# Layer-0 softmax normalisation on the Vector engine regrouped into smaller steps, with module constants tidied

A Trainium2 kernel in raw Bass, reviewed for correctness before it was run.

## The reference

~~~python
import numpy as np
import jax
import jax.numpy as jnp
def _softmax(x, axis=-1):
    return jax.nn.softmax(x, axis=axis)
def _gelu(x):
    return jax.nn.gelu(x, approximate=True)
def _silu(x):
    return jax.nn.silu(x)
def _sigmoid(x):
    return jax.nn.sigmoid(x)
def _layernorm(x, axis=-1, eps=1e-05):
    m = jnp.mean(x, axis=axis, keepdims=True)
    v = jnp.var(x, axis=axis, keepdims=True)
    return (x - m) / jnp.sqrt(v + eps)
def _scatter_add(tgt, idx, src, axis=0):
    return tgt.at[idx].add(src)
def _segment_sum(src, seg, n):
    return jax.ops.segment_sum(src, seg, n)
kernel_name = 'mk_cond_resid_d4_seqx_r8_c7121c'
def setup_inputs(seed: int=0):
    np.random.seed(seed)
    _w = jnp.asarray
    def _rec_inputs():
        import jax
        import jax.numpy as jnp
        _rk = jax.random.key(seed)
        x = 7.22e-05 + 1 * jax.random.normal(jax.random.fold_in(_rk, 1), (16, 128, 256), jnp.float32)
        _lenS = 128 - jax.random.randint(jax.random.fold_in(_rk, 7), (16,), 0, max(1, 128 // 4) + 1, jnp.int32)
        _lenS2 = 128 - jax.random.randint(jax.random.fold_in(_rk, 8), (16,), 0, max(1, 128 // 4) + 1, jnp.int32)
        cond_2048 = jax.random.bernoulli(jax.random.fold_in(_rk, 11), 0.8975, (16, 256)).astype(jnp.float32)
        return (x, cond_2048)
    x, cond_2048 = _rec_inputs()
    def _L0_cond_setup():
        import jax, jax.numpy as jnp
        import numpy as np
        import math
        D_MODEL = 128
        NUM_HEAD = 16
        NEG_INF = -1e+30
        key = jax.random.key(seed)
        k_x, k_m, k_q, k_k, k_v = jax.random.split(key, 5)
        B, C, T = (4, D_MODEL, 256)
        x = jax.random.normal(k_x, (B, C, T), dtype=jnp.float32)
        mask = (jax.random.uniform(k_m, (B, T)) < 0.9).astype(jnp.float32)
        limit = math.sqrt(6.0 / (C + C))
        Wq = jax.random.uniform(k_q, (C, C), minval=-limit, maxval=limit, dtype=jnp.float32)
        Wk = jax.random.uniform(k_k, (C, C), minval=-limit, maxval=limit, dtype=jnp.float32)
        Wv = jax.random.uniform(k_v, (C, C), minval=-limit, maxval=limit, dtype=jnp.float32)
        b = jnp.zeros((1,), dtype=jnp.float32)
        return {'x': x, 'mask': mask, 'Wq': Wq, 'Wk': Wk, 'Wv': Wv, 'b': b}
    _L0_cond_all = _L0_cond_setup()
    _L0_cond_in = {k: v for k, v in _L0_cond_all.items() if k in ('Wq', 'Wk', 'Wv', 'b')}
    del _L0_cond_all
    def _L1_cond_setup():
        import jax, jax.numpy as jnp
        import numpy as np
        HEADS = 16
        EPS = 1e-06
        def _rms_norm(x, g):
            xf = x.astype(jnp.float32)
            y = xf * jax.lax.rsqrt(jnp.mean(xf * xf, axis=-1, keepdims=True) + EPS)
            return y.astype(x.dtype) * g
        key = jax.random.key(seed)
        ks = jax.random.split(key, 6)
        b, n, dim, emb_dim = (4, 256, 256, 256)
        d_head = dim // HEADS
        return {'x': jax.random.normal(ks[0], (b, n, dim), jnp.float32), 'emb': jax.random.normal(ks[1], (b, 1, emb_dim), jnp.float32), 'W_emb': jax.random.normal(ks[2], (emb_dim, 2 * dim), jnp.float32) * emb_dim ** (-0.5), 'b_emb': jnp.zeros((2 * dim,), jnp.float32), 'g_norm': jnp.ones((dim,), jnp.float32), 'W_qkv': jax.random.normal(ks[3], (dim, 3 * dim), jnp.float32) * dim ** (-0.5), 'g_q': jnp.ones((d_head,), jnp.float32), 'g_k': jnp.ones((d_head,), jnp.float32), 'W_out': jax.random.normal(ks[4], (dim, dim), jnp.float32) * dim ** (-0.5)}
    _L1_cond_all = _L1_cond_setup()
    _L1_cond_in = {k: v for k, v in _L1_cond_all.items() if k in ('W_emb', 'b_emb', 'g_norm', 'W_qkv', 'g_q', 'g_k', 'W_out')}
    del _L1_cond_all
    def _L2_cond_setup():
        import jax, jax.numpy as jnp
        import numpy as np
        DIM = 256
        H = 16
        DH = 128
        INNER = H * DH
        MLP = 4 * DIM
        B, T = (2, 256)
        EPS = 1e-06
        def _ln(x):
            mu = jnp.mean(x, axis=-1, keepdims=True)
            var = jnp.var(x, axis=-1, keepdims=True)
            return (x - mu) * jax.lax.rsqrt(var + EPS)
        key = jax.random.key(seed)
        ks = jax.random.split(key, 12)
        s = 0.02
        return {'x': jax.random.normal(ks[0], (B, T, DIM), jnp.float32), 'timestep_embed': jax.random.normal(ks[1], (B, DIM), jnp.float32), 'ada_w': jax.random.normal(ks[2], (DIM, 6 * DIM), jnp.float32) * s, 'ada_b': jnp.zeros((6 * DIM,), jnp.float32), 'qkv_w': jax.random.normal(ks[3], (DIM, 3 * INNER), jnp.float32) * s, 'qkv_b': jnp.zeros((3 * INNER,), jnp.float32), 'out_w': jax.random.normal(ks[4], (INNER, DIM), jnp.float32) * s, 'out_b': jnp.zeros((DIM,), jnp.float32), 'ffn_w1': jax.random.normal(ks[5], (DIM, MLP), jnp.float32) * s, 'ffn_b1': jnp.zeros((MLP,), jnp.float32), 'ffn_w2': jax.random.normal(ks[6], (MLP, DIM), jnp.float32) * s, 'ffn_b2': jnp.zeros((DIM,), jnp.float32)}
    _L2_cond_all = _L2_cond_setup()
    _L2_cond_in = {k: v for k, v in _L2_cond_all.items() if k in ('ada_w', 'ada_b', 'qkv_w', 'qkv_b', 'out_w', 'out_b', 'ffn_w1', 'ffn_b1', 'ffn_w2', 'ffn_b2')}
    del _L2_cond_all
    def _L3_cond_setup():
        import jax, jax.numpy as jnp
        import numpy as np
        B, T, D = (16, 128, 256)
        key = jax.random.key(seed)
        k0, k1, k2, k3 = jax.random.split(key, 4)
        scale = 1.0 / np.sqrt(D)
        return {'initial_state': jax.random.normal(k0, (B, D), jnp.float32), 'inputs': jax.random.normal(k1, (B, T, D), jnp.float32), 'W_ih': jax.random.normal(k2, (D, 3 * D), jnp.float32) * scale, 'W_hh': jax.random.normal(k3, (D, 3 * D), jnp.float32) * scale, 'b_ih': jnp.zeros((3 * D,), jnp.float32), 'b_hh': jnp.zeros((3 * D,), jnp.float32)}
    _L3_cond_all = _L3_cond_setup()
    _L3_cond_in = {k: v for k, v in _L3_cond_all.items() if k in ('W_ih', 'W_hh', 'b_ih', 'b_hh')}
    del _L3_cond_all
    return {'x': x, 'cond_2048': cond_2048, 'L0_cond_Wq': _L0_cond_in['Wq'], 'L0_cond_Wk': _L0_cond_in['Wk'], 'L0_cond_Wv': _L0_cond_in['Wv'], 'L0_cond_b': _L0_cond_in['b'], 'L1_cond_W_emb': _L1_cond_in['W_emb'], 'L1_cond_b_emb': _L1_cond_in['b_emb'], 'L1_cond_g_norm': _L1_cond_in['g_norm'], 'L1_cond_W_qkv': _L1_cond_in['W_qkv'], 'L1_cond_g_q': _L1_cond_in['g_q'], 'L1_cond_g_k': _L1_cond_in['g_k'], 'L1_cond_W_out': _L1_cond_in['W_out'], 'L2_cond_ada_w': _L2_cond_in['ada_w'], 'L2_cond_ada_b': _L2_cond_in['ada_b'], 'L2_cond_qkv_w': _L2_cond_in['qkv_w'], 'L2_cond_qkv_b': _L2_cond_in['qkv_b'], 'L2_cond_out_w': _L2_cond_in['out_w'], 'L2_cond_out_b': _L2_cond_in['out_b'], 'L2_cond_ffn_w1': _L2_cond_in['ffn_w1'], 'L2_cond_ffn_b1': _L2_cond_in['ffn_b1'], 'L2_cond_ffn_w2': _L2_cond_in['ffn_w2'], 'L2_cond_ffn_b2': _L2_cond_in['ffn_b2'], 'L3_cond_W_ih': _L3_cond_in['W_ih'], 'L3_cond_W_hh': _L3_cond_in['W_hh'], 'L3_cond_b_ih': _L3_cond_in['b_ih'], 'L3_cond_b_hh': _L3_cond_in['b_hh']}
def reference(x, cond_2048, L0_cond_Wq, L0_cond_Wk, L0_cond_Wv, L0_cond_b, L1_cond_W_emb, L1_cond_b_emb, L1_cond_g_norm, L1_cond_W_qkv, L1_cond_g_q, L1_cond_g_k, L1_cond_W_out, L2_cond_ada_w, L2_cond_ada_b, L2_cond_qkv_w, L2_cond_qkv_b, L2_cond_out_w, L2_cond_out_b, L2_cond_ffn_w1, L2_cond_ffn_b1, L2_cond_ffn_w2, L2_cond_ffn_b2, L3_cond_W_ih, L3_cond_W_hh, L3_cond_b_ih, L3_cond_b_hh):
    import jax
    import jax.numpy as jnp
    def _L0_cond_ref(x, mask, Wq, Wk, Wv, b):
        import jax, jax.numpy as jnp
        import numpy as np
        import math
        D_MODEL = 128
        NUM_HEAD = 16
        NEG_INF = -1e+30
        B, C, T = x.shape
        H = NUM_HEAD
        Dh = C // H
        def proj(W):
            y = jnp.einsum('oc,bct->bto', W, x)
            return y.reshape(B, T, H, Dh).transpose(0, 2, 1, 3)
        Q, K, V = (proj(Wq), proj(Wk), proj(Wv))
        att = jnp.einsum('bhqd,bhkd->bhqk', Q, K) * (1.0 / math.sqrt(Dh))
        att = att + b[0]
        m = mask[:, None, None, :]
        att = att * m + (1.0 - m) * NEG_INF
        att = jax.nn.softmax(att, axis=-1)
        y = jnp.einsum('bhqk,bhkd->bhqd', att, V)
        y = y.transpose(0, 2, 1, 3).reshape(B, T, C)
        return y.transpose(0, 2, 1)
    def _L1_cond_ref(x, emb, W_emb, b_emb, g_norm, W_qkv, g_q, g_k, W_out):
        import jax, jax.numpy as jnp
        import numpy as np
        HEADS = 16
        EPS = 1e-06
        def _rms_norm(x, g):
            xf = x.astype(jnp.float32)
            y = xf * jax.lax.rsqrt(jnp.mean(xf * xf, axis=-1, keepdims=True) + EPS)
            return y.astype(x.dtype) * g
        b, n, dim = x.shape
        h = HEADS
        d = dim // h
        scale_shift = emb @ W_emb + b_emb
        scale, shift = jnp.split(scale_shift, 2, axis=-1)
        xn = _rms_norm(x, g_norm) * (1.0 + scale) + shift
        qkv = xn @ W_qkv
        qkv = qkv.reshape(b, n, 3, h, d)
        q, k, v = jnp.moveaxis(qkv, 2, 0)
        q = jnp.swapaxes(q, 1, 2)
        k = jnp.swapaxes(k, 1, 2)
        v = jnp.swapaxes(v, 1, 2)
        q = _rms_norm(q, g_q)
        k = _rms_norm(k, g_k)
        logits = jnp.einsum('bhqd,bhkd->bhqk', q, k) * d ** (-0.5)
        attn = jax.nn.softmax(logits, axis=-1)
        o = jnp.einsum('bhqk,bhkd->bhqd', attn, v)
        o = jnp.swapaxes(o, 1, 2).reshape(b, n, dim)
        return o + o @ W_out
    def _L2_cond_ref(x, timestep_embed, ada_w, ada_b, qkv_w, qkv_b, out_w, out_b, ffn_w1, ffn_b1, ffn_w2, ffn_b2):
        import jax, jax.numpy as jnp
        import numpy as np
        DIM = 256
        H = 16
        DH = 128
        INNER = H * DH
        MLP = 4 * DIM
        B, T = (2, 256)
        EPS = 1e-06
        def _ln(x):
            mu = jnp.mean(x, axis=-1, keepdims=True)
            var = jnp.var(x, axis=-1, keepdims=True)
            return (x - mu) * jax.lax.rsqrt(var + EPS)
        Bc, Tc, D = x.shape
        ada = (timestep_embed @ ada_w + ada_b)[:, None, :]
        shift1, scale1, gate1, shift2, scale2, gate2 = jnp.split(ada, 6, axis=-1)
        x1 = _ln(x) * (1.0 + scale1) + shift1
        qkv = (x1 @ qkv_w + qkv_b).reshape(Bc, Tc, 3, H, DH)
        q, k, v = (qkv[:, :, 0], qkv[:, :, 1], qkv[:, :, 2])
        scale = DH ** (-0.5)
        attn = jnp.einsum('bthd,bshd->bhts', q, k) * scale
        attn = jax.nn.softmax(attn, axis=-1)
        attn_out = jnp.einsum('bhts,bshd->bthd', attn, v).reshape(Bc, Tc, INNER)
        attn_out = attn_out @ out_w + out_b
        x = x + gate1 * attn_out
        x2 = _ln(x) * (1.0 + scale2) + shift2
        h = jax.nn.gelu(x2 @ ffn_w1 + ffn_b1, approximate=False)
        x = x + gate2 * (h @ ffn_w2 + ffn_b2)
        return x
    def _L3_cond_ref(initial_state, inputs, W_ih, W_hh, b_ih, b_hh):
        import jax, jax.numpy as jnp
        import numpy as np
        B, T, D = (16, 128, 256)
        def cell(h, x):
            gi = x @ W_ih + b_ih
            gh = h @ W_hh + b_hh
            i_r, i_z, i_n = jnp.split(gi, 3, axis=-1)
            h_r, h_z, h_n = jnp.split(gh, 3, axis=-1)
            r = jax.nn.sigmoid(i_r + h_r)
            z = jax.nn.sigmoid(i_z + h_z)
            n = jnp.tanh(i_n + r * h_n)
            h_new = (1.0 - z) * n + z * h
            return (h_new, h_new)
        xs = jnp.swapaxes(inputs, 0, 1)
        _, hs = jax.lax.scan(cell, initial_state, xs)
        return jnp.swapaxes(hs, 0, 1)
    x = x + _L0_cond_ref(x, cond_2048, L0_cond_Wq, L0_cond_Wk, L0_cond_Wv, L0_cond_b)
    x = x + _L1_cond_ref(x, cond_2048[:, None, :], L1_cond_W_emb, L1_cond_b_emb, L1_cond_g_norm, L1_cond_W_qkv, L1_cond_g_q, L1_cond_g_k, L1_cond_W_out)
    x = x + _L2_cond_ref(x, cond_2048, L2_cond_ada_w, L2_cond_ada_b, L2_cond_qkv_w, L2_cond_qkv_b, L2_cond_out_w, L2_cond_out_b, L2_cond_ffn_w1, L2_cond_ffn_b1, L2_cond_ffn_w2, L2_cond_ffn_b2)
    x = x + _L3_cond_ref(cond_2048, x, L3_cond_W_ih, L3_cond_W_hh, L3_cond_b_ih, L3_cond_b_hh)
    return x
_drawn_inputs = setup_inputs
def setup_inputs(seed=0):
    import zlib
    import numpy as np
    out = dict(_drawn_inputs(seed))
    spreads = {'L1_cond_b_emb': (0.0, 0.1),
     'L1_cond_g_norm': (1.0, 0.2),
     'L1_cond_g_q': (1.0, 0.539),
     'L1_cond_g_k': (1.0, 0.6),
     'L2_cond_ada_b': (0.0, 0.726),
     'L2_cond_qkv_b': (0.0, 0.8),
     'L2_cond_out_b': (0.0, 0.8),
     'L2_cond_ffn_b1': (0.0, 0.8),
     'L2_cond_ffn_b2': (0.0, 0.8),
     'L3_cond_b_ih': (0.0, 0.793),
     'L3_cond_b_hh': (0.0, 2.0)}
    factors = {'L2_cond_ffn_w1': 4.866, 'L2_cond_ffn_w2': 4.614}
    for name, (base, spread) in spreads.items():
        noise = np.random.default_rng([zlib.crc32(name.encode()), seed]).standard_normal(out[name].shape)
        drawn = base * np.exp(spread * noise) if base else spread * noise
        out[name] = jnp.asarray(drawn.astype(out[name].dtype))
    for name, factor in factors.items():
        out[name] = (out[name] * factor).astype(out[name].dtype)
    return out
~~~

## The kernel before

This version passed the check below.

Parts that the change does not touch are left out, as marked.

~~~python
from contextlib import ExitStack
import concourse.bass as bass
import numpy as np
from concourse import mybir
ALU = mybir.AluOpType
ACT = mybir.ActivationFunctionType
AX = mybir.AxisListType
F32 = mybir.dt.float32
BF16 = mybir.dt.bfloat16
P = 128
B, N, D = 16, 128, 256
KT = D // P
H = 16
NEG = -1e30
NPART = 3
DH0 = N // H
TERMS = NPART * NPART * DH0
ROWS0 = TERMS + NPART
PAIRS = H // 2
ORDER0 = [4 * (n % 4) + n // 4 for n in range(H)]
VBLK = 160
DH1 = D // H
G1 = 4
EPS = 1e-6
DH2 = 128
INNER = H * DH2
MLP = 4 * D
SCALE2 = float(DH2) ** -0.5
G2 = H // 4
GATES = 3 * KT
UNROLL = 8
IDLE = 3
def carry(eng, m):
    eng.sem_inc(m.passed, 1)
class Chain:
    def __init__(self, eng, sem, base=0):
        self.eng, self.sem, self.base, self.n = eng, sem, base, 0
    def link(self, ins):
        self.n += 1
        ins.then_inc(self.sem, 1)
        self.eng.wait_ge(self.sem, self.base + self.n)
def program(nc, a, out):
    with ExitStack() as ctx:
        def sb(name, shape, dt=F32):
            return ctx.enter_context(nc.sbuf_tensor(name, shape, dt))
        def sem(name):
            return ctx.enter_context(nc.semaphore(name))
        m = Mem()
        m.ps = ctx.enter_context(nc.psum_tensor("ps", [P, 8, 512], F32))
        m.X = sb("X", [P, B, D])
        m.ident = sb("ident", [P, P])
        m.identb = sb("identb", [P, P], BF16)
        m.condT = sb("condT", [P, KT, B])
        m.mod1 = sb("mod1", [P, 2 * KT, B])
        m.ada = sb("ada", [P, 6 * KT, B])
        m.A1 = sb("A1", [P, KT, B])
        m.gb = sb("gb", [P, 2 * KT, B])
        m.nhalf = sb("nhalf", [P, 2 * H])
        m.w_qkv1 = sb("w_qkv1", [P, KT, 3 * D])
        m.w_out1 = sb("w_out1", [P, KT, D])
# ... lines 61 to 70 left out
        m.bih, m.bhh = m.cols[:, 344:350], m.cols[:, 352:358]
        m.small_loaded = sem("small_loaded")
        m.passed = sem("passed")
        m.dma_x = sem("x_loaded")
# ... lines 75 to 130 left out
def cond_products(nc, pe, m, bank):
    w_emb, ada_w, _ = cond_views(m)
    pe.wait_ge(m.cond_loaded, 16 * 8)
    for w, n, c0 in ((w_emb, 4, 0), (ada_w, 12, 4)):
        for c in range(n):
            for k in range(KT):
                mm = nc.tensor.matmul(m.ps[:, bank, (c0 + c) * B:(c0 + c + 1) * B], w[:, k, c * P:(c + 1) * P],
                                      m.condT[:, k, :], start=(k == 0), stop=(k == KT - 1))
    mm.then_inc(m.cond_ps, 1)
def cond_vectors(nc, dve, m, bank):
# ... lines 141 to 145 left out
    dve.wait_ge(m.cond_loaded, 16 * 8)
    mp = m.ps[:, bank, 0:256].rearrange("p (c b) -> p c b", b=B)
    c.link(nc.vector.tensor_tensor(m.mod1[:], mp[:, 0:4], bc(b_emb), ALU.add))
    c.link(nc.vector.tensor_tensor(m.ada[:], mp[:, 4:16], bc(ada_b), ALU.add))
# ... lines 150 to 160 left out
def load_l1(sp, a, m):
# ... lines 162 to 164 left out
    for g in range(8):
        r = slice(DH1 * g, DH1 * (g + 1))
        sp.dma_start(m.gq[r, :], a["L1_cond_g_q"].unsqueeze(1)).then_inc(m.small_loaded, 16)
        sp.dma_start(m.gk[r, :], a["L1_cond_g_k"].unsqueeze(1)).then_inc(m.small_loaded, 16)
    for n, dst in (("L2_cond_qkv_b", m.bq), ("L2_cond_ffn_b1", m.b1), ("L3_cond_b_ih", m.bih), ("L3_cond_b_hh", m.bhh)):
        sp.dma_start(dst, a["col_" + n]).then_inc(m.small_loaded, 16)
def phase_l0(nc, a, m, sem):
    stacks = m.big[:].rearrange("p (s n) -> p s n", s=3)
# ... lines 173 to 183 left out
    yraw = w.take(2 * D)
    rinv = w.take(D)
    yn = w.take(D)
    sqx = w.take(D)
# ... lines 188 to 192 left out
    MC = 2 * H // 2
# ... lines 194 to 197 left out
    scratch = nc.dram_tensor("qk_scratch", [2, 2, NPART, DH0, H, D], BF16, kind="Internal").ap()
    bias_d = nc.dram_tensor("bias_scratch", [B, NPART, D], BF16, kind="Internal").ap()
# ... lines 200 to 202 left out
    (w_loaded, bias_split, bias_stored, qk_proj, qk_evac, v_proj, v_evac, parts_ready, scr_written,
     by_query, nmax_s, mstep, mparts_s, mturned, mrow_s, by_key, exp_s, pv_s, yraw_s, selected, rinv_s, normed,
     x1_s, gstep, ones_s, b_loaded, vstep, squared, pstep) = [sem(n) for n in names]
    xs_loaded = [sem(f"l0_xs_loaded{u}") for u in range(2)]
# ... lines 207 to 209 left out
    LOADS = 16 * (NPART + 2)
    ROWSB = ROWS0 + NPART
    A_BANK, S_BANK, Y_BANK, J_BANK = 0, 2, 6, 7
    exists = lambda c: not (type(c) is int and c >= B)
    before = lambda c: type(c) is int and c < 0
    def bodies(eng, body):
        body(0)
# ... lines 217 to 220 left out
    with nc.Block() as block:
# ... lines 222 to 288 left out
        def _(pe):
# ... lines 290 to 312 left out
            def scores_by_query(c, u, n):
# ... lines 314 to 317 left out
                for q in range(2):
                    mm = nc.tensor.matmul(m.ps[:, A_BANK + n % 2, q * D:(q + 1) * D], q_st[0:ROWS0, u, n, q * P:(q + 1) * P],
                                          k_st[0:ROWS0, u, n], start=True, stop=True)
                mm.then_inc(by_query, 1)
            def turn_max(c, f):
# ... lines 323 to 325 left out
                elif not (type(c) is int and c == 0):
                    pe.wait_ge(v_evac, c + 1)
                mm = nc.tensor.matmul(m.ps[0:NPART * MC, J_BANK, 0:P], mparts[:, f].rearrange("p a c -> p (a c)"), m.identb[:],
                                      start=True, stop=True)
                mm.then_inc(mturned, 1)
            def scores_by_key(c, u, p):
# ... lines 332 to 335 left out
                for s in range(2):
                    for k in range(2):
                        mm = nc.tensor.matmul(m.ps[:, S_BANK + 2 * (p % 2) + s, k * D:(k + 1) * D],
                                              k_st[0:ROWSB, u, 2 * p + s, k * P:(k + 1) * P], q_st[0:ROWSB, u, 2 * p + s],
                                              start=True, stop=True)
                mm.then_inc(by_key, 1)
            def pv(c, u, g, k):
# ... lines 343 to 347 left out
                for j in range(4):
                    mm = nc.tensor.matmul(m.ps[32 * j:32 * j + 32, Y_BANK, (g // 2) * D:(g // 2 + 1) * D],
                                          vz[:, u, k, 4 * g + j], prob[:, 2 * (g % 2) + j // 2, j % 2, k],
                                          start=(g % 2 == 0 and k == 0), stop=(g % 2 == 1 and k == 1),
# ... lines 352 to 354 left out
            def select(c):
# ... lines 356 to 359 left out
                for e in range(2):
                    for g in range(2):
                        mm = nc.tensor.matmul(m.ps[:, J_BANK, e * D:(e + 1) * D], sel[:, e, g], yraw[:, g * D:(g + 1) * D],
                                              start=(g == 0), stop=(g == 1))
                mm.then_inc(selected, 1)
# ... lines 365 to 376 left out
            def body(i):
                for u in range(2):
                    b = 2 * i + u
                    for p in range(PAIRS):
# ... lines 381 to 384 left out
                        if p == 5 and exists(b + 1):
                            turn_max(b + 1, 0)
                        if p < 2 and not before(b - 1):
                            pv(b - 1, 1 - u, 3, p)
                        if p >= 2:
# ... lines 390 to 394 left out
                        if p == 1:
                            turn_max(b, 1)
                        if p == 2 and not before(b - 1):
                            select(b - 1)
                        if p == 3 and exists(b + 1):
# ... lines 400 to 407 left out
        def _(act):
            def exps(c, p):
# ... lines 410 to 412 left out
                s = S_BANK + 2 * (p % 2)
                nc.scalar.activation(prob[:, p % 4].rearrange("p s k t -> p s (k t)"), m.ps[:, s:s + 2], ACT.Exp).then_inc(exp_s, 1)
            def copy_max(c, f):
                act.wait_ge(mturned, 2 * c + f + 1)
                if not (type(c) is int and c == 0):
                    act.wait_ge(max_loaded[f], 16 * c)
                nc.scalar.activation(mrow[0:NPART * MC, f], m.ps[0:NPART * MC, J_BANK, 0:P], ACT.Copy).then_inc(mrow_s, 1)
            def load_max(c, u, f):
                act.wait_ge(mrow_s, 2 * c + f + 1)
# ... lines 422 to 424 left out
            def copy_y(c):
                act.wait_ge(pv_s, 4 * c + 4)
                if not (type(c) is int and c == 0):
                    act.wait_ge(selected, c)
                nc.scalar.activation(yraw, m.ps[:, Y_BANK], ACT.Copy).then_inc(yraw_s, 1)
            def square(c):
                act.wait_ge(x1_s, c + 1)
# ... lines 432 to 437 left out
            def body(i):
                for u in range(2):
                    b = 2 * i + u
                    for p in range(PAIRS):
                        exps(b, p)
                        if p == 1 and not before(b - 1):
                            copy_y(b - 1)
                        if p == 1:
                            copy_max(b, 1)
                            load_max(b, u, 1)
                        if p == 5 and exists(b + 1):
                            copy_max(b + 1, 0)
                            load_max(b + 1, 1 - u, 0)
                        if p == 6 and not before(b - 1):
                            square(b - 1)
            bodies(act, body)
# ... lines 454 to 456 left out
        def _(dve):
# ... lines 458 to 473 left out
            def evac_qk(c, u):
                dve.wait_ge(qk_proj, c + 1)
                if not (type(c) is int and c == 0):
                    dve.wait_ge(parts_ready, c)
                nc.vector.tensor_copy(qk[:, 0:D], m.ps[:, J_BANK, 0:D])
                nc.vector.scalar_tensor_tensor(out=qk[:, D:2 * D], in0=m.ps[:, J_BANK, D:2 * D], scalar=SCALE0,
                                               in1=mask[:, u], op0=ALU.mult, op1=ALU.mult).then_inc(qk_evac, 1)
            def evac_v(c, u):
                dve.wait_ge(v_proj, c + 1)
                if not (type(c) is int and c < 2):
                    dve.wait_ge(pv_s, 4 * (c - 1))
                dst = vz[:, u].rearrange("p k (g r j) c -> p (k g) r j c", r=2, j=4)
                src = m.ps[:, J_BANK, 0:D].rearrange("p (a r j d) -> p a r j d", a=4, r=2, j=4)
                for r in range(2):
                    ins = nc.vector.tensor_copy(dst[:, :, r, :, 16 * r:16 * r + 8], src[:, :, r])
                ins.then_inc(v_evac, 1)
            def maxes(c, n):
                dve.wait_ge(by_query, H * c + n + 1)
                nc.vector.tensor_reduce(nmax[:, n // 8, 2 * (n % 8):2 * (n % 8) + 2],
                                        m.ps[:, A_BANK + n % 2].rearrange("p (q t) -> p q t", q=2), AX.X, ALU.max,
                                        negate=True).then_inc(nmax_s, 1)
            def split_max(c, f, k):
                s = 2 * (2 * c + f)
                if k == 0:
                    if not (type(c) is int and c == 0):
                        dve.wait_ge(mturned, 2 * c + f - 1)
                    dve.wait_ge(nmax_s, H * c + 8 * f + 8)
                    carry(dve, m)
                    nc.vector.tensor_copy(mparts[:, f, 0], nmax[:, f]).then_inc(mstep, 1)
                elif k == 1:
                    dve.wait_ge(mstep, s + 1)
                    nc.vector.tensor_tensor(mrest, nmax[:, f], mparts[:, f, 0], ALU.subtract)
                    nc.vector.tensor_tensor(mparts[:, f, 1], nmax[:, f], mparts[:, f, 0], ALU.subtract).then_inc(mstep, 1)
                else:
                    dve.wait_ge(mstep, s + 2)
                    nc.vector.tensor_tensor(mparts[:, f, 2], mrest, mparts[:, f, 1], ALU.subtract).then_inc(mparts_s, 1)
            def recip(c):
                dve.wait_ge(selected, c + 1)
                nc.vector.reciprocal(rinv, m.ps[:, J_BANK, D:2 * D]).then_inc(rinv_s, 1)
            def norm(c):
                dve.wait_ge(rinv_s, c + 1)
                if not (type(c) is int and c == 0):
                    dve.wait_ge(x1_s, c)
                nc.vector.tensor_tensor(yn, m.ps[:, J_BANK, 0:D], rinv, ALU.mult).then_inc(normed, 1)
            evac_qk(0, 0)
            evac_v(0, 0)
            evac_qk(1, 1)
            evac_qk(2, 0)
            cond_vectors(nc, dve, m, Y_BANK)
            for n in range(H):
                maxes(0, n)
                if n in (7, 8, 9):
                    split_max(0, 0, n - 7)
            def body(i):
                for u in range(2):
                    b = 2 * i + u
                    for p in range(PAIRS):
                        for s in range(2):
                            n = 2 * p + s
                            if n < 3:
                                split_max(b, 1, n)
                            if exists(b + 1):
                                maxes(b + 1, n)
                                if n in (7, 8, 9):
                                    split_max(b + 1, 0, n - 7)
                            if n == 5 and not before(b - 1):
                                recip(b - 1)
                            if n == 6 and not before(b - 1):
                                norm(b - 1)
                            if n == 8 and exists(b + 1):
                                evac_v(b + 1, 1 - u)
                            if n == 13 and exists(b + 3):
                                evac_qk(b + 3, 1 - u)
            bodies(dve, body)
            recip(B - 1)
            norm(B - 1)
        @block.gpsimd
        def _(pool):
            def split(b):
                c = Chain(pool, pstep, 3 * b)
                pool.wait_ge(qk_evac, b + 1)
                if not (type(b) is int and b == 0):
                    pool.wait_ge(scr_written, 32 * b)
                carry(pool, m)
                c.link(nc.gpsimd.tensor_copy(parts[:, 0], qk))
                c.link(nc.gpsimd.tensor_tensor(rest, qk, parts[:, 0], ALU.subtract))
                carry(pool, m)
                c.link(nc.gpsimd.tensor_copy(parts[:, 1], rest))
                nc.gpsimd.tensor_tensor(parts[:, 2], rest, parts[:, 1], ALU.subtract).then_inc(parts_ready, 1)
            def add(b):
                pool.wait_ge(normed, b + 1)
                nc.gpsimd.tensor_tensor(row(m.X, b), row(m.X, b), yn, ALU.add).then_inc(x1_s, 1)
            for c in range(3):
                split(c)
            pool.wait_ge(m.dma_x, 64)
            def body(i):
                for u in range(2):
                    b = 2 * i + u
                    if not before(b - 1):
                        add(b - 1)
                    if exists(b + 3):
                        split(b + 3)
# ... lines 576 to 589 left out
def phase_l1(nc, a, m, sem):
# ... lines 591 to 611 left out
    rsum = m.cols[:, 160:192].rearrange("p (u h) -> p u h", u=2)
    rinv = m.cols[:, 192:208]
    gq, gk = m.gq, m.gk
    hmask = m.cols[:, 216:224]
# ... lines 616 to 618 left out
    (set_done, raw_s, msq_s, rx_s, xn_s, xnT_ps, xnT_s, qk_ps, msk_s, rqk_s, qkn_s, qkT_ps, kz_s,
     v_ps, v_s, scores_s, nmax_s, exp_s, pt_ps, pts_s, pv_s, oraw_s, rinv_s, rrep_s, rt_ps, rts_s, oT_s, out_ps, x_s,
     vstep, gstep) = [sem(n) for n in names]
    QK, VB, KTB, SB, TB, OB, RB = 0, 1, 2, 3, 5, 6, 7
    bank = lambda k, lo=0, hi=512: m.ps[:, k, lo:hi]
    head = lambda n, j: 8 * (n // 2) + 2 * j + n % 2
    def bodies(eng, body):
# ... lines 626 to 629 left out
    with nc.Block() as block:
        @block.tensor
        def _(pe):
# ... lines 633 to 673 left out
            def pv(c, u, n):
# ... lines 675 to 678 left out
                for j in range(4):
                    h = head(n, j)
                    g = n // 2
                    mm = nc.tensor.matmul(m.ps[32 * j:32 * j + 32, OB, g * P:(g + 1) * P],
                                          vz[:, u, h // 2, 32 * (h % 2):32 * (h % 2) + 32], pts[:, n % 2, j * P:(j + 1) * P],
                                          start=(n % 2 == 0), stop=(n % 2 == 1), tile_position=(0, 32 * j))
# ... lines 685 to 764 left out
                nc.scalar.activation(rts, bank(RB, 0, D), ACT.Copy).then_inc(rts_s, 1)
            copy_qk(0, 0)
            copy_v(0, 0)
            copy_qk(1, 1)
            exps(0, 0, 0)
            def body(i, first=False, last=False):
                for u in range(2):
                    b = 2 * i + u
                    head_, tail = first and u == 0, last and u == 1
                    for n in range(4):
                        if n < 3:
                            exps(b, u, n + 1)
                        elif not tail:
                            exps(b + 1, 1 - u, 0)
                        if n == 1 and not last:
                            copy_qk(b + 2, u)
                        copy_pt(b, n)
                        if n == 1 and not head_:
                            copy_r(b - 1)
                        if n == 2 and not tail:
                            copy_v(b + 1, 1 - u)
            bodies(act, body)
            copy_r(B - 1)
        @block.vector
        def _(dve):
            for u in range(2):
                nc.vector.memset(vz[:, u], 0.0).then_inc(set_done, 1)
            dve.wait_ge(m.small_loaded, 16 * 20)
            dve.wait_ge(set_done, 3)
            nc.vector.tensor_scalar(gq, gq, float(DH1) ** -0.5, None, ALU.mult).then_inc(set_done, 1)
            nc.vector.tensor_scalar(hmask, hmask, gk, None, ALU.mult).then_inc(vstep, 1)
            dve.wait_ge(set_done, 4)
            dve.wait_ge(vstep, 1)
            def mean_x(c0, c1, k):
                nc.vector.tensor_scalar(msq[:, c0:c1], m.ssq[:, c0:c1], 1.0 / D, EPS, ALU.mult, ALU.add).then_inc(msq_s, 1)
            def norm_x(c):
                dve.wait_ge(xnT_ps, c)
                nc.vector.tensor_scalar(xn, row(m.X, c), rx[:, bass.ds(c, 1)], None, ALU.mult).then_inc(xn_s, 1)
            def modulate(c, u):
                dve.wait_ge(xnT_ps, c + 1)
                for k in range(KT):
                    ins = nc.vector.tensor_scalar(xnT[:, u, k], bank(VB, D + k * P, D + (k + 1) * P), col(m.A1, k, c),
                                                  col(m.mod1, KT + k, c), ALU.mult, ALU.add)
                ins.then_inc(xnT_s, 1)
            def mean_qk(c, u):
                dve.wait_ge(raw_s, c + 1)
                if not (type(c) is int and c < 2):
                    dve.wait_ge(rqk_s, c - 1)
                nc.vector.tensor_reduce(ssk, sq.rearrange("p (h d) -> p h d", d=DH1), AX.X, ALU.add).then_inc(vstep, 1)
                dve.wait_ge(vstep, c + 2)
                nc.vector.tensor_scalar(msk[:, u], ssk, 1.0 / DH1, EPS, ALU.mult, ALU.add).then_inc(msk_s, 1)
            def norm_qk(c, u):
                dve.wait_ge(rqk_s, c + 1)
                dve.wait_ge(qkT_ps, c)
                nc.vector.tensor_tensor(qkn.rearrange("p (h d) -> p h d", d=DH1), raw[:, u].rearrange("p (h d) -> p h d", d=DH1),
# ... lines 820 to 826 left out
            def maxes(c, n):
                dve.wait_ge(scores_s, 4 * c + n + 1)
                nc.vector.tensor_reduce(nmax[:, n % 2], bank(SB + n % 2).rearrange("p (h t) -> p h t", h=4), AX.X, ALU.max,
                                        negate=True).then_inc(nmax_s, 1)
            def recip(c, u):
                dve.wait_ge(exp_s, 4 * (c + 1))
                dve.wait_ge(rrep_s, c)
                nc.vector.reciprocal(rinv, rsum[:, u]).then_inc(rinv_s, 1)
            def take_o(c):
                dve.wait_ge(pv_s, 4 * (c + 1) + 2)
# ... lines 837 to 861 left out
            def body(i, first=False, last=False):
                for u in range(2):
                    b = 2 * i + u
                    head_, tail = first and u == 0, last and u == 1
                    for n in range(4):
# ... lines 867 to 872 left out
                        if n == 0 and not head_:
                            recip(b - 1, 1 - u)
                        if n == 0 and not first:
                            add(b - 2)
# ... lines 877 to 891 left out
            bodies(dve, body)
            recip(B - 1, 1)
            take_o(B - 1)
            add(B - 2)
# ... lines 896 to 898 left out
        def _(pool):
# ... lines 900 to 913 left out
            def spread(c):
                pool.wait_ge(rinv_s, c + 1)
                pool.wait_ge(rt_ps, c)
                carry(pool, m)
                nc.gpsimd.tensor_copy(rrep.rearrange("p (h d) -> p h d", d=DH1),
                                      rinv.unsqueeze(2).broadcast_to([P, H, DH1])).then_inc(rrep_s, 1)
            pow_x(0, 2, 0)
            pow_qk(0, 0)
# ... lines 922 to 933 left out
def phase_l2(nc, a, m, sem):
# ... lines 935 to 949 left out
    rsum = m.cols[:, 24:28]
    rinv = m.cols[:, 32:36]
    bq = m.bq
    wqkv = m.big[:].rearrange("p (k g n) -> p k g n", k=KT, g=3)
    wo = m.ring[:, 0:4096].rearrange("p (h n) -> p h n", h=H)
    names = ("l2_var l2_rstd l2_xn l2_xT_ps l2_x1T l2_q_ps l2_k_ps l2_v_ps l2_q l2_k l2_v l2_scores "
             "l2_nmax l2_exp l2_rinv l2_pn l2_pt_ps l2_pts l2_pv l2_oT l2_out_ps l2_ao l2_back_ps l2_x l2_vstep").split()
    (var_s, rstd_s, xn_s, xT_ps, x1T_s, q_ps, k_ps, v_ps, q_s, k_s, v_s, scores_s, nmax_s, exp_s, rinv_s,
     pn_s, pt_ps, pts_s, pv_s, oT_s, out_ps, ao_s, back_ps, x_s, vstep) = [sem(n) for n in names]
    QB, KB, VB, SB, TB, OB, AB = 0, 1, 2, 3, 4, 5, 6
    bank = lambda k, lo=0, hi=512: m.ps[:, k, lo:hi]
    four = lambda v: v.rearrange("p (h t) -> p h t", h=4)
    def bodies(eng, body):
# ... lines 963 to 966 left out
    with nc.Block() as block:
# ... lines 968 to 1065 left out
                act.wait_ge(v_ps, n + 1)
                nc.scalar.activation(vv[:, g % 2], bank(VB), ACT.Copy).then_inc(v_s, 1)
            def exps(b, g):
                n = 4 * b + g
                act.wait_ge(nmax_s, n + 1)
                act.wait_ge(pn_s, n)
                for h in range(4):
                    ins = nc.scalar.activation(prob[:, h], bank(SB, h * P, (h + 1) * P), ACT.Exp, bias=nmax[:, h:h + 1],
                                               accum_out=rsum[:, h:h + 1])
                ins.then_inc(exp_s, 1)
            def copy_pt(b, g):
                n = 4 * b + g
                act.wait_ge(pt_ps, n + 1)
                act.wait_ge(pv_s, n)
                nc.scalar.activation(pts.rearrange("p h t -> p (h t)"), bank(TB), ACT.Copy).then_inc(pts_s, 1)
            copy_v(0, 0)
            def body(b, first=False, last=False):
                for g in range(4):
                    exps(b, g)
                    if g < 3:
                        copy_v(b, g + 1)
                    elif not last:
                        copy_v(b + 1, 0)
                    copy_pt(b, g)
            bodies(act, body)
        @block.vector
        def _(dve):
            dve.wait_ge(m.small_loaded, 16 * 20)
            nc.vector.tensor_scalar(bq[:, 0:H], bq[:, 0:H], SCALE2, None, ALU.mult).then_inc(vstep, 1)
            dve.wait_ge(vstep, 1)
            def stats_x(c):
                nc.vector.bn_stats(stats, row(m.X, c)).then_inc(vstep, 1)
                dve.wait_ge(vstep, 2 * c + 2)
                carry(dve, m)
                nc.vector.bn_aggr(mv, stats).then_inc(vstep, 1)
                dve.wait_ge(vstep, 2 * c + 3)
                nc.vector.tensor_scalar(var, mv[:, 1:2], EPS, None, ALU.add).then_inc(var_s, 1)
            def norm_x(c):
                dve.wait_ge(rstd_s, c + 1)
                nc.vector.tensor_scalar(xn, row(m.X, c), mv[:, 0:1], rstd, ALU.subtract, ALU.mult).then_inc(xn_s, 1)
            def modulate(c):
                dve.wait_ge(xT_ps, c + 1)
                for k in range(KT):
                    ins = nc.vector.tensor_scalar(x1T[:, k], bank(SB, k * P, (k + 1) * P), col(m.ada, KT + k, c),
                                                  col(m.ada, k, c), ALU.mult, ALU.add)
                ins.then_inc(x1T_s, 1)
            def copy_qk(b, g):
                n = 4 * b + g
                dve.wait_ge(q_ps, n + 1)
                nc.vector.scalar_tensor_tensor(out=qT, in0=four(bank(QB)), scalar=SCALE2,
                                               in1=bq[:, 4 * g:4 * g + 4].unsqueeze(2).broadcast_to([P, 4, P]),
                                               op0=ALU.mult, op1=ALU.add).then_inc(q_s, 1)
                dve.wait_ge(k_ps, n + 1)
                nc.vector.tensor_tensor(kT, four(bank(KB)), bq[:, H + 4 * g:H + 4 * g + 4].unsqueeze(2).broadcast_to([P, 4, P]),
                                        ALU.add).then_inc(k_s, 1)
            def maxes(b, g):
                n = 4 * b + g
                dve.wait_ge(scores_s, n + 1)
                nc.vector.tensor_reduce(nmax, four(bank(SB)), AX.X, ALU.max, negate=True).then_inc(nmax_s, 1)
            def recip(b, g):
                n = 4 * b + g
                dve.wait_ge(exp_s, n + 1)
                nc.vector.reciprocal(rinv, rsum).then_inc(rinv_s, 1)
            def copy_o(b, g):
                n = 4 * b + g
# ... lines 1131 to 1147 left out
            def body(b, first=False, last=False):
                for g in range(4):
                    maxes(b, g)
                    recip(b, g)
                    if g == 0 and not last:
                        stats_x(b + 1)
# ... lines 1154 to 1170 left out
        def _(pool):
# ... lines 1172 to 1175 left out
            def normalise(b, g):
                n = 4 * b + g
                pool.wait_ge(rinv_s, n + 1)
                pool.wait_ge(pt_ps, n)
                nc.gpsimd.tensor_tensor(pn, prob, rinv.unsqueeze(2).broadcast_to([P, 4, P]), ALU.mult).then_inc(pn_s, 1)
            def both(b):
                pool.wait_ge(x_s, b + 1)
# ... lines 1183 to 1193 left out
def phase_ffn(nc, a, m, sem):
    w = Space(m.work)
    GB = 4
    GT = GB * P
    NG = B // GB
    MC = MLP // P
# ... lines 1200 to 1221 left out
    HB, XB, OB, RB = 0, 2, 4, 6
    bank = lambda k, lo=0, hi=512: m.ps[:, k, lo:hi]
    def bodies(eng, body):
        for g in range(NG):
            body(g, first=g == 0, last=g == NG - 1)
    with nc.Block() as block:
# ... lines 1228 to 1273 left out
                pe.wait_ge(h_s, MC * (g + 1) if last else MC * (g + 2))
                for c in range(GATES):
                    if c >= 2:
                        pe.wait_ge(gi_s, GATES * g + c - 1)
                    for k in range(KT):
                        mm = nc.tensor.matmul(bank(HB + c % 2), m.w_ih[:, k, c * P:(c + 1) * P], x3T[:, k], start=(k == 0), stop=(k == KT - 1))
                    mm.then_inc(gi_ps, 1)
            pe.wait_ge(m.dma_w[1], 16)
            turn_x(0)
            def body(g, first=False, last=False):
                for c in range(MC):
                    up(g, c)
                    if c == 3 and not first:
                        turn_back(g - 1)
                if not first:
                    turn_x3(g - 1)
                down(g)
                if not last:
                    turn_x(g + 1)
                if not first:
                    gates(g - 1)
            bodies(pe, body)
            turn_back(NG - 1)
            turn_x3(NG - 1, last=True)
            gates(NG - 1, last=True)
        @block.scalar
        def _(act):
            act.wait_ge(m.small_loaded, 16 * 20)
            act.wait_ge(bg_s, 1)
            def gelus(g):
                for c in range(MC):
                    act.wait_ge(h_ps, MC * g + c + 1)
                    if c == 0:
                        act.wait_ge(o_ps, g)
                    nc.scalar.activation(hT[:, c], bank(HB + c % 2), ACT.Gelu, bias=b1[:, c:c + 1]).then_inc(h_s, 1)
            def copy_x3(g):
                act.wait_ge(x3T_ps, g + 1)
                act.wait_ge(gi_ps, GATES * g)
                for k in range(KT):
                    ins = nc.scalar.activation(x3T[:, k], bank(XB + k), ACT.Copy)
                ins.then_inc(x3T_s, 1)
            def copy_gates(g):
                for c in range(GATES):
                    act.wait_ge(gi_ps, GATES * g + c + 1)
                    nc.scalar.activation(gi[:, c, bass.ds(GB * g, GB), :], bank(HB + c % 2).rearrange("p (b t) -> p b t", b=GB),
                                         ACT.Identity, bias=bg[:, c:c + 1]).then_inc(gi_s, 1)
            def body(g, first=False, last=False):
                gelus(g)
                if not first:
                    copy_x3(g - 1)
                    copy_gates(g - 1)
            bodies(act, body)
            copy_x3(NG - 1)
            copy_gates(NG - 1)
        @block.vector
        def _(dve):
            dve.wait_ge(m.small_loaded, 16 * 20)
            nc.vector.tensor_tensor(bg[:, 0:4], bih[:, 0:4], bhh[:, 0:4], ALU.add)
            nc.vector.tensor_copy(bg[:, 4:6], bih[:, 4:6]).then_inc(bg_s, 1)
            def norm_x(g):
                for b in range(GB):
                    ins = nc.vector.bn_stats(stats[:, b], row(m.XA, GB * g + b))
                ins.then_inc(vstep, 1)
                dve.wait_ge(vstep, 2 * g + 1)
                carry(dve, m)
                for b in range(GB):
                    ins = nc.vector.bn_aggr(mv[:, b], stats[:, b])
                ins.then_inc(vstep, 1)
                dve.wait_ge(vstep, 2 * g + 2)
                nc.vector.tensor_scalar(var, mv[:, :, 1], EPS, None, ALU.add).then_inc(var_s, 1)
                dve.wait_ge(rstd_s, g + 1)
                dve.wait_ge(xT_ps, g)
                for b in range(GB):
                    ins = nc.vector.tensor_scalar(xn[:, b], row(m.XA, GB * g + b), mv[:, b, 0:1], rstd[:, b:b + 1],
                                                  ALU.subtract, ALU.mult)
                ins.then_inc(xn_s, 1)
            def modulate(g):
                dve.wait_ge(xT_ps, g + 1)
                dve.wait_ge(h_ps, MC * g)
                for k in range(KT):
                    for b in range(GB):
                        ins = nc.vector.tensor_scalar(x2T[:, k, b * P:(b + 1) * P], bank(XB + k, b * P, (b + 1) * P),
                                                      col(m.ada, 4 * KT + k, GB * g + b), col(m.ada, 3 * KT + k, GB * g + b),
                                                      ALU.mult, ALU.add)
# ... lines 1358 to 1413 left out
def phase_gru(nc, a, m, sem, out):
# ... lines 1415 to 1432 left out
    RB, NB, ZB = 0, 1, 2
    LINKS = 3
    hparts = lambda u, j: hp[:, u].rearrange("p k (a b) -> p k a b", a=NPART)[:, :, j]
    parts_sum = lambda k: m.ps[:, k, 0:96].rearrange("p (c a b) -> p c b a", c=KT, a=NPART)
    def steps(eng, body):
        with eng.Fori(0, N // UNROLL) as i:
            for s in range(UNROLL):
                body(UNROLL * i + s, s % 2)
    with nc.Block() as block:
        @block.tensor
        def _(pe):
            pe.wait_ge(m.split, 1)
            pe.wait_ge(bn_s, 1)
            def time_step(t, u):
                for _ in range(IDLE):
                    nc.tensor.matmul(m.ps[:, 7], m.identb[:], m.whp[:, 0, 0, 0:512], start=True, stop=True)
                first = lambda k: m.ps[:, k, 0:96].rearrange("p (c a b) -> p c a b", c=KT, a=NPART)[:, :, 0]
                gate = lambda k: gi[:, bass.ds(t, 1), 2 * k * B:2 * (k + 1) * B].rearrange("p o n -> p (o n)")
                for bk, read, add in ((RB, r_pre, gate(0)), (NB, n_sum, bn.rearrange("p c b -> p (c b)")), (ZB, z_pre, gate(1))):
# ... lines 1452 to 1454 left out
                for bk, c0, done in ((RB, 0, r_ps), (NB, 4, n_ps), (ZB, 2, z_ps)):
                    for c in range(KT):
                        for k in range(KT):
                            for j in range(NPART):
                                mm = nc.tensor.matmul(m.ps[:, bk, 48 * c:48 * c + 48],
                                                      m.whp[:, j, k, (c0 + c) * P:(c0 + c + 1) * P], hp[:, u, k],
                                                      start=False, stop=(k == KT - 1 and j == NPART - 1), skip_group_check=True)
# ... lines 1462 to 1464 left out
            for q in range(B // 2):
                if q >= 4:
                    pe.wait_ge(summed, q - 3)
                for b in range(2):
                    for k in range(KT):
                        mm = nc.tensor.transpose(m.ps[:, 4 + q % 4, b * D + k * P:b * D + (k + 1) * P], hist[:, k, 2 * q + b],
                                                 m.ident[:])
                mm.then_inc(turned, 1)
# ... lines 1473 to 1546 left out
def kernel(**inputs):
# ... lines 1548 to 1560 left out
    args = {n: nc.dram_tensor(f"in_{n}", v.shape, mybir.dt.from_np(v.dtype), kind="ExternalInput").ap()
            for n, v in laid.items()}
    out = nc.dram_tensor("out", (B, N, D), F32, kind="ExternalOutput").ap()
# ... lines 1564 to 1567 left out
~~~

## The change

In the layer-0 attention phase, the Vector engine's reciprocal of the selected softmax sums is cut into two 128-column halves, placed after different score-maximum reductions. The multiply that uses them moves one slot later. No single piece of normalisation work then sits for long between the row-maximum reductions that free the score banks for TensorE. The change also drops module constants taken to be no longer used, and names the number of small constant loads `SMALL` instead of repeating the literal 20.

~~~diff
--- before.py
+++ after.py
@@ -16,21 +16,18 @@
 DH0 = N // H
 TERMS = NPART * NPART * DH0
 ROWS0 = TERMS + NPART
 PAIRS = H // 2
-ORDER0 = [4 * (n % 4) + n // 4 for n in range(H)]
-VBLK = 160
 DH1 = D // H
-G1 = 4
 EPS = 1e-6
 DH2 = 128
 INNER = H * DH2
 MLP = 4 * D
 SCALE2 = float(DH2) ** -0.5
-G2 = H // 4
 GATES = 3 * KT
 UNROLL = 8
 IDLE = 3
+SMALL = 8 + 8 + 4
 def carry(eng, m):
     eng.sem_inc(m.passed, 1)
 class Chain:
     def __init__(self, eng, sem, base=0):
@@ -506,13 +503,14 @@
                     nc.vector.tensor_tensor(mparts[:, f, 1], nmax[:, f], mparts[:, f, 0], ALU.subtract).then_inc(mstep, 1)
                 else:
                     dve.wait_ge(mstep, s + 2)
                     nc.vector.tensor_tensor(mparts[:, f, 2], mrest, mparts[:, f, 1], ALU.subtract).then_inc(mparts_s, 1)
-            def recip(c):
+            def recip(c, half):
                 dve.wait_ge(selected, c + 1)
-                nc.vector.reciprocal(rinv, m.ps[:, J_BANK, D:2 * D]).then_inc(rinv_s, 1)
+                nc.vector.reciprocal(rinv[:, half * P:(half + 1) * P],
+                                     m.ps[:, J_BANK, D + half * P:D + (half + 1) * P]).then_inc(rinv_s, 1)
             def norm(c):
-                dve.wait_ge(rinv_s, c + 1)
+                dve.wait_ge(rinv_s, 2 * (c + 1))
                 if not (type(c) is int and c == 0):
                     dve.wait_ge(x1_s, c)
                 nc.vector.tensor_tensor(yn, m.ps[:, J_BANK, 0:D], rinv, ALU.mult).then_inc(normed, 1)
             evac_qk(0, 0)
@@ -535,18 +533,19 @@
                             if exists(b + 1):
                                 maxes(b + 1, n)
                                 if n in (7, 8, 9):
                                     split_max(b + 1, 0, n - 7)
-                            if n == 5 and not before(b - 1):
-                                recip(b - 1)
-                            if n == 6 and not before(b - 1):
+                            if n in (5, 6) and not before(b - 1):
+                                recip(b - 1, n - 5)
+                            if n == 7 and not before(b - 1):
                                 norm(b - 1)
                             if n == 8 and exists(b + 1):
                                 evac_v(b + 1, 1 - u)
                             if n == 13 and exists(b + 3):
                                 evac_qk(b + 3, 1 - u)
             bodies(dve, body)
-            recip(B - 1)
+            recip(B - 1, 0)
+            recip(B - 1, 1)
             norm(B - 1)
         @block.gpsimd
         def _(pool):
             def split(b):
@@ -788,9 +787,9 @@
         @block.vector
         def _(dve):
             for u in range(2):
                 nc.vector.memset(vz[:, u], 0.0).then_inc(set_done, 1)
-            dve.wait_ge(m.small_loaded, 16 * 20)
+            dve.wait_ge(m.small_loaded, 16 * SMALL)
             dve.wait_ge(set_done, 3)
             nc.vector.tensor_scalar(gq, gq, float(DH1) ** -0.5, None, ALU.mult).then_inc(set_done, 1)
             nc.vector.tensor_scalar(hmask, hmask, gk, None, ALU.mult).then_inc(vstep, 1)
             dve.wait_ge(set_done, 4)
@@ -1089,9 +1088,9 @@
                     copy_pt(b, g)
             bodies(act, body)
         @block.vector
         def _(dve):
-            dve.wait_ge(m.small_loaded, 16 * 20)
+            dve.wait_ge(m.small_loaded, 16 * SMALL)
             nc.vector.tensor_scalar(bq[:, 0:H], bq[:, 0:H], SCALE2, None, ALU.mult).then_inc(vstep, 1)
             dve.wait_ge(vstep, 1)
             def stats_x(c):
                 nc.vector.bn_stats(stats, row(m.X, c)).then_inc(vstep, 1)
@@ -1297,9 +1296,9 @@
             turn_x3(NG - 1, last=True)
             gates(NG - 1, last=True)
         @block.scalar
         def _(act):
-            act.wait_ge(m.small_loaded, 16 * 20)
+            act.wait_ge(m.small_loaded, 16 * SMALL)
             act.wait_ge(bg_s, 1)
             def gelus(g):
                 for c in range(MC):
                     act.wait_ge(h_ps, MC * g + c + 1)
@@ -1326,9 +1325,9 @@
             copy_x3(NG - 1)
             copy_gates(NG - 1)
         @block.vector
         def _(dve):
-            dve.wait_ge(m.small_loaded, 16 * 20)
+            dve.wait_ge(m.small_loaded, 16 * SMALL)
             nc.vector.tensor_tensor(bg[:, 0:4], bih[:, 0:4], bhh[:, 0:4], ALU.add)
             nc.vector.tensor_copy(bg[:, 4:6], bih[:, 4:6]).then_inc(bg_s, 1)
             def norm_x(g):
                 for b in range(GB):
~~~

## The check

The check is the build for the chip, then a run in the instruction-level simulator with its race detector on. The run must end, and the outputs must be finite and agree with the reference within bounds. The ways it can end:

A. it passes
B. a data race: two accesses to the same memory (SBUF, PSUM or DRAM) that nothing orders, a PSUM bank conflict among them
C. a semaphore race: a wait that different increments can meet, or an increment or clear that is not ordered with a wait and can change what the wait sees
D. deadlock or hang: instructions wait on each other for ever, whether the build finds the cycle, the simulator stops, or the run times out
E. NaN or inf turns up in an output or on the way
F. wrong values: finite, but they differ from the reference by more than the check allows
G. a read of memory that was never written or still holds another tile's data, or an access out of bounds
H. the build refuses the kernel: no space, an operand or instruction that the hardware rules do not allow, or a check of the builder such as low-precision accumulation
I. the chip stops the program with an error

## The review, before the run

**Semaphore `rinv_s`.** Each call of `recip(c, half)` increments it once, so every `c` now gives two increments. The calls at `n in (5, 6)` serve `c = b - 1` for b = 1..15, and the epilogue serves `c = B - 1` with both halves. The total is 32.
- The wait is now `dve.wait_ge(rinv_s, 2 * (c + 1))`, which for c = 15 is 32.
- At b = 0, `before(-1)` skips both `recip` and `norm`, so the counts stay aligned on every trip.
- The increments and the wait are all on the Vector engine, in order.
- `rinv_s` in the L1 and L2 phases is a separate local.
- A left-out wait on the old count would now be met early, but none is likely. The last J_BANK reader before reuse is `norm`, so PE reuse needs `normed` or something later.

**Buffer `rinv`.** The halves write columns 0:128 and 128:256, reading PSUM columns 256:384 and 384:512 of J_BANK. They are disjoint and together cover the old range. `norm` reads all 256 columns only after both completions. `recip(c, ·)` overwrites what `norm(c - 1)` read. Both halves keep `dve.wait_ge(selected, c + 1)`, and the path to `select(c)` on PE already had to be ordered behind the previous `norm` for J_BANK.

**J_BANK.** The PE order within a trip is `turn_max(b, 1)` at p = 1, `select(b - 1)` at p = 2, the value projection for b + 1 apparently at p = 3, then `turn_max(b + 1, 0)` at p = 5.
- The value projection overwrites columns 0:D, which `norm` reads. Could its ordering have come by accident from `nmax_s`? The two A banks suggest that scores n = 7 need only maxima up to n = 5. That precedes even the old `norm` at n = 6, so an explicit later wait must already have existed.
- `turn_max(b + 1, 0)` waits for `v_evac`, which follows `norm` in Vector order.

**Deadlock from moving `norm` to n = 7.** This is the place to distrust most. `norm(b - 1)` now follows `maxes(b + 1, 7)` and `split_max(b + 1, 0, 0)`.
- `maxes(b + 1, 7)` needs query scores 6 and 7 from PE slot p = 3. The value projection comes last in that slot. The query-score calls fall in an earlier left-out part of the slot, so PE issues scores 7 before it blocks on `norm`.
- Scores 8 come in p = 4, after the projection. `maxes(b + 1, 8)` is after `norm`, so no cycle closes. One slot later it would have closed.
- `split_max(b + 1, 0, 0)` waits on `mturned` 2b + 1, which is `turn_max(b, 0)` from the previous trip.
- `evac_v(b + 1, ·)` stays at n = 8, after `norm`.
- `norm` waits `x1_s >= b - 1`. Pool did `add(b - 2)` in its previous trip, before `split(b + 2)`.
- ACT's `square(b - 1)` at p = 6 still finds `add(b - 1)` reachable.

**Buffer `yn`.** `dve.wait_ge(x1_s, c)` still guards overwriting, and Pool still waits `normed`, whose count is unchanged.

**Last trip.** For b = 15 no maxima are taken. The halves and `norm` for 14 run, then the epilogue does 15 after the final `select`.

**`SMALL`.** 8 + 8 + 4 = 20 matches the loop of eight pairs plus four column loads in `load_l1`. All four replaced waits keep the value 320.

**Operands.** The slices have equal shapes [128, 128] in fp32. One PSUM input is legal, as the Trainium skill's "PSUM — Partial Sum Buffer" allows the Vector engine a single PSUM tensor input.

**Numerics.** The same reciprocals are computed element by element, so values do not change.

**Removed names.** `ORDER0`, `VBLK`, `G1` and `G2` appear in no shown line. In layer 0 the shown code uses natural head order, and literal 4s are used. A left-out use would stop the build, and this cannot be fully closed.

Chances: A 91%, B 2%, C 1%, D 2%, E 0.3%, F 0.7%, G 0.5%, H 2.3%, I 0.2%.

Forecast: A

## The result

The version passed the check.

## Which parts matter

Each of these was run through the same check:

- the change without its part at lines 792 to 1093 (from `dve.wait_ge(m.small_loaded, 16 * 20)`) of the kernel before: passed the check
- the change without its part at lines 1301 to 1330 (from `act.wait_ge(m.small_loaded, 16 * 20)`) of the kernel before: passed the check

## Why

The change has three parts: the split reciprocal with the later `norm` in layer 0, the name `SMALL`, and four deleted constants. The full version passed.

**`rinv_s` counts.** Each `recip(c, half)` increments once. The calls under `n in (5, 6)` cover c = 0 to 14, since `before(b - 1)` skips b = 0. That makes 30 increments, and the two epilogue calls make 32. `dve.wait_ge(rinv_s, 2 * (c + 1))` asks for exactly the total reached after both halves of the same c, and 32 for c = 15.
- Had the wait stayed at `c + 1`, then at c = 0 it would be met by the first half alone. From c = 1 on, c + 1 ≤ 2c, so earlier trips would already have met it. That wait would then not order `norm` behind both halves, and in the epilogue no other Vector instruction stands between them (not run).
- With one epilogue call the count would stop at 31 and `norm(B - 1)` would never start (not run).

**`rinv` contents.** The halves write disjoint columns 0:128 and 128:256. They read PSUM columns from `D + half * P`, so together they cover the old D to 2D. Dropping the `D +` would take reciprocals of the values instead of the sums (not run).

**The move of `norm` to n = 7.** In Vector order, `maxes(b + 1, 7)` and `split_max(b + 1, 0, 0)` now stand in front of `norm(b - 1)`.
- The `split_max` waits for `mturned` 2b + 1, which `turn_max(b, 0)` gave in the trip before.
- `maxes(b + 1, 7)` needs query score 7. A cycle would need TensorE to block on `norm(b - 1)`, directly or through another engine, in front of that score. The kernel before already had `maxes(b + 1, 6)` in front of `norm` at n = 6 and passed, so score 6 could not stand behind such a block. Of the query scores only score 7 is a new demand, and the pass shows that it too is reachable.
- `evac_v(b + 1, 1 - u)` stays at n = 8, behind `norm`. If the value projection waits for `norm`, as sharing J_BANK suggests, then `evac_v` waits for `v_proj` from a projection that itself needs `norm`. Putting `norm` behind `evac_v` would then hang (not run).

**`yn`.** `dve.wait_ge(x1_s, c)` still guards its overwrite, and Pool still waits on `normed`, which counts one per row as before.

**`SMALL`.** `load_l1` issues 8 × 2 + 4 = 20 loads in the shown lines, so every replaced wait is still 320. Both runs that kept the literal 20 at one group of these waits passed, as the equal values imply.

**Deleted names.** A live use would raise a Python error during the build, and none did.

The evidence leaves some things open. Neither run with a part left out isolates the layer-0 change. The TensorE waits that keep the last `select` and the value projection off J_BANK until `norm` is done are among the omitted lines, so that they exist is inferred from the passes and their exact form is not known. So, for the last row, is the ordering of `recip(c, ·)` behind the read by `norm(c - 1)`. Whether the regrouping saves time was not measured.

## On a chip

The Trainium skill's "VectorE: DVE Perf Modes" says the pipeline drain does not make a read after a write on the same engine safe, so on a chip `norm` depends on its `rinv_s` wait, most plainly in the epilogue, where the reciprocals stand directly in front of it, and the code gives the right count. The J_BANK hand-over between TensorE, ScalarE and VectorE rests on waits partly left out, and nothing shown is a chip run.

## The review in hindsight

The forecast of a pass was right. Two steps decided it: counting `rinv_s` to 32 with the skip at b = 0 and the two epilogue calls, and putting the new slot of `norm` against the slots of the query scores ("One slot later it would have closed").

The deadlock argument rested on where TensorE issues score 7, which lies in omitted lines. A firmer step was available from what was shown. The version before already had `maxes(b + 1, 6)` in front of `norm` at n = 6 and passed, so among the query scores only score 7, from the same pair, was new. The review used the old slot of `norm` for the J_BANK question but not for this one.

It said that a wait left on the old count would be met early, but not what that would do to `norm`, which is the reason for doubling the wait. Keeping a small chance open for a hidden use of the deleted names was fair, since no shown line could close it.

## What to carry to other kernels

When one signalling instruction is split into several, recount every wait on its semaphore over the first trip, the loop and the epilogue, because an old threshold on a growing counter can be met by earlier trips. When an instruction moves later in an in-order engine's program, list the waits that now stand in front of it and ask whether any of their producers blocks on the moved instruction, directly or through another engine. The old passing order narrows that list to the waits that are new.
